# A limit on how many indirect DMAs from the GpSimd queue are under way, in the edge scatter of the layout phase and in the per-layer overflow gathers

A Trainium2 kernel in raw Bass, reviewed for correctness before it was run.

## The reference

~~~python
import numpy as np
import jax
import jax.numpy as jnp
def _softmax(x, axis=-1):
    return jax.nn.softmax(x, axis=axis)
def _gelu(x):
    return jax.nn.gelu(x, approximate=True)
def _silu(x):
    return jax.nn.silu(x)
def _sigmoid(x):
    return jax.nn.sigmoid(x)
def _layernorm(x, axis=-1, eps=1e-05):
    m = jnp.mean(x, axis=axis, keepdims=True)
    v = jnp.var(x, axis=axis, keepdims=True)
    return (x - m) / jnp.sqrt(v + eps)
def _scatter_add(tgt, idx, src, axis=0):
    return tgt.at[idx].add(src)
def _segment_sum(src, seg, n):
    return jax.ops.segment_sum(src, seg, n)
kernel_name = 'mk_gnn_preln_d1_gnn_r16_8da1f6'
def setup_inputs(seed: int=0):
    np.random.seed(seed)
    _w = jnp.asarray
    def _rec_inputs():
        import jax
        import jax.numpy as jnp
        _gk = jax.random.key(seed)
        x = -0.000202 + 1 * jax.random.normal(jax.random.fold_in(_gk, 1), (6250, 64), jnp.float32)
        _s = jax.random.randint(jax.random.fold_in(_gk, 2), (100000,), 0, 6250, jnp.int32)
        _d = jax.random.randint(jax.random.fold_in(_gk, 3), (100000,), 0, 6250, jnp.int32)
        _loop = jnp.arange(6250, dtype=jnp.int32)
        src = jnp.concatenate([_s, _d, _loop])
        dst = jnp.concatenate([_d, _s, _loop])
        _o = jnp.argsort(dst, stable=True)
        src = src[_o]
        dst = dst[_o]
        edge_attr_64 = -5.16925e-05 + 1.00005 * jax.random.normal(jax.random.fold_in(_gk, 11), (206250, 64), jnp.float32)
        return (x, src, dst, edge_attr_64)
    x, src, dst, edge_attr_64 = _rec_inputs()
    def _L0_gnn_setup():
        import jax, jax.numpy as jnp
        import numpy as np
        N = 6250
        E = 100000
        C = 64
        H = 64
        L = 4
        EPS_MSG = 1e-07
        LN_EPS = 1e-05
        def _layernorm(x, g, b):
            mu = jnp.mean(x, axis=-1, keepdims=True)
            var = jnp.mean(jnp.square(x - mu), axis=-1, keepdims=True)
            return (x - mu) * jax.lax.rsqrt(var + LN_EPS) * g + b
        def _genconv(h, edge_attr, src, dst, w1, b1, g1, bb1, w2, b2, t):
            msg = jax.nn.relu(h[src] + edge_attr) + EPS_MSG
            m = msg * t
            seg_max = jax.lax.stop_gradient(jax.ops.segment_max(m, dst, num_segments=N))
            ex = jnp.exp(m - seg_max[dst])
            denom = jax.ops.segment_sum(ex, dst, num_segments=N)
            alpha = ex / (denom[dst] + 1e-16)
            agg = jax.ops.segment_sum(msg * alpha, dst, num_segments=N)
            out = h + agg
            z = jax.nn.relu(_layernorm(out @ w1 + b1, g1, bb1))
            return z @ w2 + b2
        key = jax.random.key(seed)
        ks = jax.random.split(key, 16)
        s = 0.05
        return {'x': jax.random.normal(ks[0], (N, C), jnp.float32), 'edge_index': jax.random.randint(ks[1], (2, E), 0, N, jnp.int32), 'edge_attr': jax.random.normal(ks[2], (E, C), jnp.float32), 'enc_node_w': jax.random.normal(ks[3], (C, H), jnp.float32) * s, 'enc_node_b': jnp.zeros((H,), jnp.float32), 'enc_edge_w': jax.random.normal(ks[4], (C, H), jnp.float32) * s, 'enc_edge_b': jnp.zeros((H,), jnp.float32), 'ln_g': jnp.ones((L, H), jnp.float32), 'ln_b': jnp.zeros((L, H), jnp.float32), 'mlp1_w': jax.random.normal(ks[5], (L, H, 2 * H), jnp.float32) * s, 'mlp1_b': jnp.zeros((L, 2 * H), jnp.float32), 'mlp_ln_g': jnp.ones((L, 2 * H), jnp.float32), 'mlp_ln_b': jnp.zeros((L, 2 * H), jnp.float32), 'mlp2_w': jax.random.normal(ks[6], (L, 2 * H, H), jnp.float32) * s, 'mlp2_b': jnp.zeros((L, H), jnp.float32), 't': jnp.ones((L,), jnp.float32)}
    _L0_gnn_all = _L0_gnn_setup()
    _L0_gnn_in = {k: v for k, v in _L0_gnn_all.items() if k in ('enc_node_w', 'enc_node_b', 'enc_edge_w', 'enc_edge_b', 'ln_g', 'ln_b', 'mlp1_w', 'mlp1_b', 'mlp_ln_g', 'mlp_ln_b', 'mlp2_w', 'mlp2_b', 't')}
    del _L0_gnn_all
    return {'x': x, 'src': src, 'dst': dst, 'edge_attr_64': edge_attr_64, 'L0_gnn_enc_node_w': _L0_gnn_in['enc_node_w'], 'L0_gnn_enc_node_b': _L0_gnn_in['enc_node_b'], 'L0_gnn_enc_edge_w': _L0_gnn_in['enc_edge_w'], 'L0_gnn_enc_edge_b': _L0_gnn_in['enc_edge_b'], 'L0_gnn_ln_g': _L0_gnn_in['ln_g'], 'L0_gnn_ln_b': _L0_gnn_in['ln_b'], 'L0_gnn_mlp1_w': _L0_gnn_in['mlp1_w'], 'L0_gnn_mlp1_b': _L0_gnn_in['mlp1_b'], 'L0_gnn_mlp_ln_g': _L0_gnn_in['mlp_ln_g'], 'L0_gnn_mlp_ln_b': _L0_gnn_in['mlp_ln_b'], 'L0_gnn_mlp2_w': _L0_gnn_in['mlp2_w'], 'L0_gnn_mlp2_b': _L0_gnn_in['mlp2_b'], 'L0_gnn_t': _L0_gnn_in['t']}
def reference(x, src, dst, edge_attr_64, L0_gnn_enc_node_w, L0_gnn_enc_node_b, L0_gnn_enc_edge_w, L0_gnn_enc_edge_b, L0_gnn_ln_g, L0_gnn_ln_b, L0_gnn_mlp1_w, L0_gnn_mlp1_b, L0_gnn_mlp_ln_g, L0_gnn_mlp_ln_b, L0_gnn_mlp2_w, L0_gnn_mlp2_b, L0_gnn_t):
    import jax
    import jax.numpy as jnp
    def _L0_gnn_ref(x, edge_index, edge_attr, enc_node_w, enc_node_b, enc_edge_w, enc_edge_b, ln_g, ln_b, mlp1_w, mlp1_b, mlp_ln_g, mlp_ln_b, mlp2_w, mlp2_b, t):
        import jax, jax.numpy as jnp
        import numpy as np
        N = 6250
        E = 100000
        C = 64
        H = 64
        L = 4
        EPS_MSG = 1e-07
        LN_EPS = 1e-05
        def _layernorm(x, g, b):
            mu = jnp.mean(x, axis=-1, keepdims=True)
            var = jnp.mean(jnp.square(x - mu), axis=-1, keepdims=True)
            return (x - mu) * jax.lax.rsqrt(var + LN_EPS) * g + b
        def _genconv(h, edge_attr, src, dst, w1, b1, g1, bb1, w2, b2, t):
            msg = jax.nn.relu(h[src] + edge_attr) + EPS_MSG
            m = msg * t
            seg_max = jax.lax.stop_gradient(jax.ops.segment_max(m, dst, num_segments=N))
            ex = jnp.exp(m - seg_max[dst])
            denom = jax.ops.segment_sum(ex, dst, num_segments=N)
            alpha = ex / (denom[dst] + 1e-16)
            agg = jax.ops.segment_sum(msg * alpha, dst, num_segments=N)
            out = h + agg
            z = jax.nn.relu(_layernorm(out @ w1 + b1, g1, bb1))
            return z @ w2 + b2
        src, dst = (edge_index[0], edge_index[1])
        h = x @ enc_node_w + enc_node_b
        e = edge_attr @ enc_edge_w + enc_edge_b
        h = _genconv(h, e, src, dst, mlp1_w[0], mlp1_b[0], mlp_ln_g[0], mlp_ln_b[0], mlp2_w[0], mlp2_b[0], t[0])
        for i in range(1, L):
            z = jax.nn.relu(_layernorm(h, ln_g[i], ln_b[i]))
            h = h + _genconv(z, e, src, dst, mlp1_w[i], mlp1_b[i], mlp_ln_g[i], mlp_ln_b[i], mlp2_w[i], mlp2_b[i], t[i])
        return jax.nn.relu(_layernorm(h, ln_g[0], ln_b[0]))
    edge_index = jnp.stack([src, dst])
    h = jnp.maximum(_layernorm(x, axis=-1), 0.0)
    x = x + _L0_gnn_ref(h, edge_index, edge_attr_64, L0_gnn_enc_node_w, L0_gnn_enc_node_b, L0_gnn_enc_edge_w, L0_gnn_enc_edge_b, L0_gnn_ln_g, L0_gnn_ln_b, L0_gnn_mlp1_w, L0_gnn_mlp1_b, L0_gnn_mlp_ln_g, L0_gnn_mlp_ln_b, L0_gnn_mlp2_w, L0_gnn_mlp2_b, L0_gnn_t)
    return x
_drawn_inputs = setup_inputs
def setup_inputs(seed=0):
    import zlib
    import numpy as np
    out = dict(_drawn_inputs(seed))
    spreads = {'L0_gnn_enc_node_b': (0.0, 0.1),
     'L0_gnn_enc_edge_b': (0.0, 0.1),
     'L0_gnn_ln_g': (1.0, 0.2),
     'L0_gnn_ln_b': (0.0, 0.1),
     'L0_gnn_mlp1_b': (0.0, 0.1),
     'L0_gnn_mlp_ln_g': (1.0, 0.2),
     'L0_gnn_mlp_ln_b': (0.0, 0.1),
     'L0_gnn_mlp2_b': (0.0, 0.1),
     'L0_gnn_t': (1.0, 0.2)}
    factors = {}
    for name, (base, spread) in spreads.items():
        noise = np.random.default_rng([zlib.crc32(name.encode()), seed]).standard_normal(out[name].shape)
        drawn = base * np.exp(spread * noise) if base else spread * noise
        out[name] = jnp.asarray(drawn.astype(out[name].dtype))
    for name, factor in factors.items():
        out[name] = (out[name] * factor).astype(out[name].dtype)
    return out
~~~

## The kernel before

This version passed the check below.

Parts that the change does not touch are left out, as marked.

~~~python
from contextlib import ExitStack
import numpy as np
import concourse.bass as bass
from concourse import mybir
from concourse.alu_op_type import AluOpType as ALU
FP32 = mybir.dt.float32
BF16 = mybir.dt.bfloat16
I32 = mybir.dt.int32
ACT = mybir.ActivationFunctionType
AX = mybir.AxisListType
EPS_MSG = 1e-07
LN_EPS = 1e-05
NEG = -3.0e38
RSQRT_SEED = 0x5F3759DF
OVER = (36, 21, 20, 19, 18, 18, 17, 17, 16, 16, 16, 15, 15, 15, 15, 14, 14, 14, 14, 13, 13, 13, 13,
        12, 12, 12, 12, 12, 11, 11, 11, 11, 11, 10, 10, 10, 10, 9, 9, 9, 9, 8, 8, 8, 7, 7, 6, 6, 5)
EDGES = (64,) + (54,) * 2 + (52,) * 2 + (50,) * 4 + (48,) * 8 + (46,) * 8 + (44,) * 10 + (42,) * 14
SCATTERED = 14
BINS, SORT = 40, 7
assert max(OVER) < BINS - 1
EP_SLICES, EP_SLOTS = 3, 28
RING, GB_BLOCKS = 60, 6
class Shapes:
    def __init__(self, nodes, edges, layers):
        self.N, self.E, self.L = nodes, edges, layers
        self.mid = edges // 2
        self.b_tile = (self.mid - 64) // 128
        self.tiles = (-(-self.mid // 128), -(-edges // 128) - self.b_tile)
        self.blocks = -(-(max(self.tiles) + 1) // 8) * 2
        self.NT = 4 * self.blocks
        self.pairs = -(-(nodes // 2 + 60) // 128)
        self.NP = 128 * self.pairs
        self.ns_hi = nodes // 2 + 40
        self.ns_lo = nodes - self.ns_hi
        self.front = self.NP - self.ns_lo
        assert self.ns_lo >= 128 * (self.pairs - 1) and self.ns_hi + self.NP < nodes + 128
        self.RP = 2 * self.NP + 128
        self.ND = -(-nodes // 128)
        self.NN = 128 * self.ND
        assert self.ND == len(OVER) == len(EDGES) == 2 * self.pairs - 1
        self.singles = 23
        self.groups = [(b, 1) for b in range(self.singles)]
        self.groups += [(b, 2) for b in range(self.singles, self.ND, 2)]
        self.G = len(self.groups)
        self.ones = [sum(n for _, n in self.groups[:s]) for s in range(self.G + 1)]
        assert self.ones[-1] == self.ND and self.G == 36
        self.turn = self.ND // 2
        ends = [d // 2 if d % 2 else self.ND - 1 - d // 2 for d in range(self.ND)]
        self.sorted = ends[self.turn:] + ends[:self.turn]
        self.place = [self.sorted.index(b) for b in range(self.ND)]
        self.V = [OVER[b] for b in self.sorted]
        self.K = [EDGES[b] for b in self.sorted]
        self.S = [self.G + v for v in self.V]
        self.SP = max(self.S)
        self.voff = [sum(self.V[:d]) for d in range(self.ND + 1)]
        self.units = [(0,)] + [(d, d + 1) for d in range(1, self.ND, 2)]
        self.where = {d: (u, i) for u, ds in enumerate(self.units) for i, d in enumerate(ds)}
        self.RT = self.NN + 1
        self.TC = -(--(-edges // 128) // 127)
        self.CH = 128 * self.TC
        self.NC = -(-edges // 512)
        self.SB = -(-(edges + 64) // 2048)
        self.ring = RING
        self.gb_at, self.gb_after, end = [], {}, 0
        for d, v in enumerate(self.V):
            at = end if end + v <= self.ring else 0
            end = at + v
            held = [e for e in range(d) if max(at, self.gb_at[e]) < min(end, self.gb_at[e] + self.V[e])]
            self.gb_at.append(at)
            self.gb_after[d] = max(held + [d - GB_BLOCKS, -1])
            if d:
                self.gb_after[d] = max(self.gb_after[d], self.gb_after[d - 1])
        edges_of = [self.groups[s][0] for s in range(0, self.G, 8)] + [self.ND]
        self.parts = list(zip(edges_of, edges_of[1:]))
        self.at = [128 * sum(self.S[:d]) for d in range(self.ND + 1)]
        self.put = self.place[-SCATTERED:]
        rest = self.place[:-SCATTERED]
        self.matched = [(rest[0],)] + list(zip(rest[1::2], rest[2::2]))
        assert SCATTERED % 2 == 0 and len({self.K[d] for d in self.put}) == 1
PACK = {}
_at = 0
for _n, _w in (("w1", 256), ("w2", 64), ("b1", 256), ("b2", 128), ("g", 128),
               ("b", 128), ("g1", 1), ("bb1", 1), ("t", 1), ("flip", 1)):
    PACK[_n] = (_at, _at + _w)
    _at += _w
PACK_COLS = _at
CONST = {}
_at = 0
for _n, _w in (("ident", 128), ("iota", 128), ("be", 128), ("prow", 2),
               ("base", 36), ("full", 49), ("iota1", 128), ("we", 128), ("wn", 128), ("bn", 128), ("cen", 128),
               ("ms", 2), ("lower", 128), ("shift", 128), ("wrap", 128), ("node", 49),
               ("bins", BINS), ("at", 49), ("most_v", 49), ("most_k", 49), ("real", 49)):
    CONST[_n] = (_at, _at + _w)
    _at += _w
CONST_COLS = _at
KEEP_COLS = CONST["wn"][0]
class Count:
    def __init__(self, sem):
        self.sem, self.n = sem, 0
    def __call__(self, ins, by=1):
        ins.then_inc(self.sem, by)
        self.n += by
        return self.n
class Landed:
    def __init__(self, sem):
        self.sem, self.n = sem, 0
    def __call__(self, ins):
        ins.then_inc(self.sem, 16)
        self.n += 16
        return self.sem, self.n
def scratch(nc, S, T):
    def dram(name, shape, dt=FP32):
        T[name] = nc.dram_tensor(name, shape, dt, kind="Internal").ap()
# ... lines 114 to 123 left out
def build(nc, S, T):
    PE, VE, AE, GP, SP = nc.tensor, nc.vector, nc.scalar, nc.gpsimd, nc.sync
    ND, G = S.ND, S.G
    top = ExitStack()
    def sb(name, shape, dt=FP32, ctx=None):
        return (ctx or top).enter_context(nc.sbuf_tensor(name, shape, dt))
    with top:
        sems = [top.enter_context(nc.semaphore(f"m{i}")) for i in range(56)]
        assert [s.num for s in sems] == list(range(sems[0].num, sems[0].num + len(sems)))
        names = iter(sems)
        pe_s, ve_s, ae_s = (next(names) for _ in range(3))
# ... lines 135 to 150 left out
        bank = [top.enter_context(nc.psum_tensor(f"bank{i}", [128, 512], FP32)) for i in range(8)]
# ... lines 152 to 311 left out
        def prepare():
            P, V, A = fresh()
            W = S.CH + 128
            with ExitStack() as pc:
# ... lines 316 to 319 left out
                floats = sb("floats", [128, 2, W], FP32, pc)
                dc, sc = ints[:, 0, :], ints[:, 1, :]
                cell, run = floats[:, 0, :], floats[:, 1, :]
                sh = sb("sh", [128, W], I32, pc)
# ... lines 324 to 364 left out
                got_d = d_l(SP.dma_start(dc[:, :], bass.AP(dl, 0, [[S.CH, 128], [1, W]])))
                got_s = s_l(SP.dma_start(sc[:, :], bass.AP(T["sl2"].tensor, 0,
                                                           [[S.CH, 128], [1, W]])))
                c_l(AE.dma_start(cst[:, :], T["cst"][:, KEEP_COLS:CONST_COLS]))
# ... lines 369 to 402 left out
                for i, (g, n) in enumerate(groups):
# ... lines 404 to 415 left out
                    k_q[i] = A(AE.activation(xr[:, c0:c0 + w], bank[5 + i % 2][:, 0:w], ACT.Relu))
                variances(len(groups) - 1)
                to_counts, to_nodes, to_ranks = (S.SB * q // 100 for q in (60, 68, 90))
                encode_to(to_counts)
# ... lines 420 to 459 left out
                awaits(VE, got_s, got_d)
                k = V(VE.tensor_scalar(sh[:, :], sc[:, :], 7, None, ALU.logical_shift_right))
                vwait(k)
                k = V(VE.tensor_scalar(sh2, sh[:, :], float(S.singles), None, ALU.add))
# ... lines 464 to 473 left out
                N = S.CH + 64
# ... lines 475 to 481 left out
                for r in range(2, 63, 2):
                    two = []
                    for q in (r, r + 1):
                        if q < 63:
                            if q in k_or:
                                vwait(k_or[q])
                            two.append((q, as_far_back(q, eq[:, q % 2, :])))
                    next(counting, None)
                    for q, k_eq in two:
# ... lines 491 to 534 left out
                vwait(k)
                k_slot = V(VE.scalar_tensor_tensor(sh[:, 0:S.CH], sc[:, 128:W], 128.0,
                                                   same[:, 64:N], ALU.mult, ALU.add))
                V(VE.tensor_tensor(nb[:, :], c["bn"], be, ALU.add))
                VE.wait_ge(pe_s, k_v[len(groups) - 1])
                k = V(VE.tensor_scalar(mu[:, 0, :], bank[7][:, 0:n2], LN_EPS, None, ALU.add))
                k = straight(rsqrt_steps(V, mu[:, 0, :], mu[:, 1, :], mu[:, 2, :], mu[:, 3, :],
                                         mui[:, :], k))
                vwait(k)
                for i, (g, n) in enumerate(groups):
# ... lines 545 to 547 left out
                    k_m[i] = V(VE.tensor_tensor(
# ... lines 549 to 551 left out
                        ALU.mult))
                vwait(k_m[len(groups) - 1])
                k_zo = V(VE.tensor_tensor(zo[:, :, :], zs[:, :, :], nb[:, None, :].broadcast_to(
                    [128, S.pairs, 128]), ALU.add))
# ... lines 556 to 572 left out
                NB = BINS * ND
# ... lines 574 to 628 left out
                vwait(k)
                VE.wait_ge(ae_s, k_b[len(k_b) - 1])
                k = V(VE.tensor_tensor(scan, scan, before, ALU.add))
                vwait(k)
# ... lines 633 to 670 left out
                encoded = straight(encoding)
                VE.wait_ge(pe_s, k_put[len(k_put) - 1])
                k_srt = V(VE.tensor_copy(srt[:, :, :], bank[4][:, 0:4 * ND].rearrange(
                    "p (q c) -> p q c", c=4)))
# ... lines 675 to 700 left out
        def sorted_path():
            with ExitStack() as fc:
# ... lines 703 to 728 left out
                landed = {
                    "pack": Landed(pk_s), "oh": [Landed(s) for s in st_s[2:4]],
                    "zp": [Landed(s) for s in ld_s[0:len(S.parts)]],
                    "gb": [Landed(s) for s in (*gq_s[0:2], *gq_s[4:6], *gq_s[10:12])],
                    "rows": [Landed(s) for s in gq_s[2:4]], "xg": [Landed(s) for s in gq_s[6:8]],
# ... lines 734 to 738 left out
        def lay(z, npd, wri, dci, outi, ovi, yc):
            P, V, A = fresh()
            units = S.matched
            last = len(units) - 1
            K = [S.K[ds[0]] for ds in units]
            M = [S.S[ds[0]] for ds in units]
            KP, MP = ([len(ds) * v[u] for u, ds in enumerate(units)] for v in (K, M))
# ... lines 746 to 753 left out
            WIDE = 102
# ... lines 755 to 800 left out
            k = {n: {} for n in ("kc", "kct", "ev", "hot", "spread", "put", "code", "turn", "row",
                                 "eq", "split", "ptg", "pick")}
            at = {n: {} for n in ("cmb", "edge", "cell", "oh", "pcm", "prows", "sc", "row", "cb", "none")}
            n_fill, n_hot, n_rows = [0], [0], [0]
            eights = [list(range(a, min(a + 8, S.singles))) for a in range(0, S.singles, 8)]
# ... lines 806 to 876 left out
            def spread(u):
# ... lines 878 to 893 left out
                for i, a in enumerate(starts):
                    n, g = min(5, 128 - a), first + i
                    if i + 2 < len(starts):
                        slots(i + 2)
                    PE.wait_ge(ve_s, k["hot"][g])
# ... lines 899 to 961 left out
                at["cb"][n] = cb_l[r](SP.dma_start(cb[:, r, :], T["rowc"][r:r + 1].rearrange(
                    "o s i -> o (s i)").broadcast_to([128, 128 * G])))
                return n, d
            def compares(n, d):
                awaits(VE, at["cb"][n])
                for eight in eights:
                    wave = cb[:, n % 2, 128 * eight[0]:128 * (eight[-1] + 1)]
                    wide = S.groups[eight[0]][1]
                    part = max(i for i in range(3) if pieces[i] <= eight[0])
                    if eight[0] == pieces[part] and part in at["oh"]:
                        awaits(VE, at["oh"][part])
                    to = oh[:, 128 * S.ones[eight[0]]:128 * S.ones[eight[-1] + 1]]
                    if wide == 1:
                        q = V(VE.tensor_scalar(to, wave, prow[:, 0:1], None, ALU.is_equal))
                    else:
                        to = to.rearrange("p (a t i) -> p a t i", t=2, i=128)
                        for t in (0, 1):
                            q = V(VE.tensor_scalar(
                                to[:, :, t, :], wave.rearrange("p (a i) -> p a i", i=128),
                                prow[:, t:t + 1], None, ALU.is_equal))
                    k["eq"][n] = q
                    if eight[-1] + 1 == (pieces + [G])[part + 1]:
                        SP.wait_ge(ve_s, q)
                        a, b = (128 * S.ones[(pieces + [G])[part + i]] for i in (0, 1))
                        at["oh"][part] = oh_l[part](SP.dma_start(T["ohd"][d, :, a:b], oh[:, a:b]))
                    yield
            def matrices(u, puts):
                VE.wait_ge(ae_s, k["code"][u])
                blocks = units[u]
                ready = [rows(d, code[:, u % 2, M[u] * i:M[u] * i + S.S[d]])
                         for i, d in enumerate(blocks)]
                k["split"][u] = k["split", blocks[-1]]
                yield
                for j in puts:
                    yield from pick(j)
                    if len(ready) == 2:
                        yield from compares(*ready.pop(0))
                    ready.append(rows(S.put[j], pcode[:, 0:S.S[S.put[j]]]))
                    yield
                for r in ready:
                    yield from compares(*r)
            def fetch_half(j, h):
                if j:
                    awaits(GP, at["sc"][j - 1, h])
                d, start = S.put[j], (rpi, rph)[h]
                at["prows"][j, h] = pe_l[h](GP.indirect_dma_start(
                    prows[:, h, :], None, T["enc"],
                    bass.IndirectOffsetOnAxis(ap=start[:, d:d + 1], axis=0)))
            def fetch_slots(j):
                d = S.put[j]
                u, i = S.where[d]
                if j >= 2:
                    GP.wait_ge(ve_s, k["ptg"][j - 2])
                at["pcm"][j] = pcm_l[j % 2](GP.indirect_dma_start(
                    pcm[:, j % 2, :], None, T["slotd"],
                    bass.IndirectOffsetOnAxis(ap=rpi[:, d:d + 1], axis=0)))
                at["z"] = zg_l(GP.indirect_dma_start(
                    z[:, u, 64 * i:64 * i + 64], None, T["zraw"],
                    bass.IndirectOffsetOnAxis(ap=dci[:, d:d + 1], axis=0)))
            def targets(j):
                d, r = S.put[j], j % 2
                if j >= 2:
                    vwait(k["pick"][j - 2])
                    awaits(VE, at["sc"][j - 2, 1])
                q0 = V(VE.tensor_scalar(row0[:, 0:1], prow[:, 0:1], float(S.S[d]),
                                        float(S.at[d]), ALU.mult, ALU.add))
                q1 = V(VE.tensor_scalar(pval[:, :], iota[:, 0:KS], srt[:, d, 1:2], None,
                                        ALU.is_lt))
                awaits(VE, at["pcm"][j])
                q2 = V(VE.tensor_scalar(psl[:, 0, :], pcm[:, r, :], 127, None, ALU.bitwise_and))
                q3 = V(VE.tensor_scalar(psl[:, 1, :], pcm[:, r, :], 7, None,
                                        ALU.logical_shift_right))
                vwait(max(q0, q1, q2, k_waste))
                q = V(VE.scalar_tensor_tensor(pto[:, :], psl[:, 0, :], row0[:, 0:1], waste[:, :],
                                              ALU.add, ALU.subtract))
                V(VE.scalar_tensor_tensor(psk[:, r, :], psl[:, 0, :], 1.0, pval[:, :], ALU.add,
                                          ALU.mult))
                vwait(max(q3, q))
                V(VE.tensor_scalar(psr[:, r, :], psl[:, 1, :], 1.0, None, ALU.add))
                q = V(VE.tensor_tensor(pto[:, :], pto[:, :], pval[:, :], ALU.mult))
                vwait(q)
                k["ptg"][j] = V(VE.tensor_tensor(ptg[:, r, :], pto[:, :], waste[:, :], ALU.add))
                vwait(k["ptg"][j])
            def empty(j):
                d = S.put[j]
                cells = T["ecell"][S.at[d]:S.at[d + 1], :].rearrange("(p s) f -> p (s f)", p=128)
                for a in range(0, S.S[d], few):
                    b = min(a + few, S.S[d])
                    at["none"][j] = none_l[j % 2](SP.dma_start(cells[:, 64 * a:64 * b],
                                                               none[:, 0:64 * (b - a)]))
            def scattering():
                SP.wait_ge(ve_s, k_none)
                for j in (0, 1):
                    empty(j)
                fetch_slots(0)
                fetch_half(0, 0)
                fetch_half(0, 1)
                targets(0)
                for j in range(SCATTERED):
                    awaits(GP, at["none"][j])
                    if j + 1 < SCATTERED:
                        fetch_slots(j + 1)
                    for e in range(KS):
                        h = e // half
                        if e % half == 0:
                            awaits(GP, at["prows"][j, h])
                            GP.wait_ge(ve_s, k["ptg"][j])
                        a = 64 * (e % half)
                        at["sc"][j, h] = sc_l[h](GP.indirect_dma_start(
                            T["ecell"], bass.IndirectOffsetOnAxis(ap=ptg[:, j % 2, e:e + 1],
                                                                  axis=0),
                            prows[:, h, a:a + 64], None))
                        if e == 5 and j:
                            fetch_half(j, 1)
                        if e == half + 5 and j + 1 < SCATTERED:
                            fetch_half(j + 1, 0)
                            targets(j + 1)
                            if j + 2 < SCATTERED:
                                SP.wait_ge(ve_s, k["ptg"][j + 1])
                                empty(j + 2)
                        yield
            def pick(j):
                d, r = S.put[j], j % 2
                vwait(k["ptg"][j])
                if j:
                    vwait(k["split", S.put[j - 1]])
                for a in range(0, S.S[d], 6):
                    n = min(6, S.S[d] - a)
                    now = hit[:, 0:n * KS].rearrange("p (s k) -> p s k", k=KS)
                    if a:
                        vwait(q)
                    q = V(VE.tensor_tensor(
                        now, iota1[:, a:a + n][:, :, None].broadcast_to([128, n, KS]),
                        psk[:, r, :][:, None, :].broadcast_to([128, n, KS]), ALU.is_equal))
                    vwait(q)
                    q = V(VE.tensor_tensor(now, now, psr[:, r, :][:, None, :].broadcast_to(
                        [128, n, KS]), ALU.mult))
                    vwait(q)
                    q = V(VE.tensor_reduce(pcode[:, a:a + n], now, AX.X, ALU.add))
                    yield
                vwait(q)
                k["pick"][j] = q
            def two_to_one(many, few):
                done = object()
                while True:
                    left = [next(steps, done) for steps in (many, many, few)].count(done)
                    if left == 3:
                        return
                    for _ in range(3 - left):
                        yield
            scatters = scattering()
            each = -(-SCATTERED * KS // (2 * len(units)))
            def scatter(n):
                for _ in range(n):
                    next(scatters, None)
            GP.wait_ge(ve_s, max(k_z, k_rpi, k_dci, k_rph))
            fetch(0)
            fetch(1)
            turn_codes(0)
            for _ in turn_edges(0):
                pass
            steps = 26 + 1 + 16 + 64 // 5
            making, share = iter(()), 0.0
            owed, n_put = [0.0], 0
            def make():
                owed[0] += share
                while owed[0] >= 1:
                    owed[0] -= 1
                    next(making, None)
            for u in range(len(units)):
                for _ in spread(u):
                    make()
                scatter(each)
                ahead = iter(())
                if u < last:
                    turn_codes(u + 1)
                    ahead = turn_edges(u + 1)
                for _ in two_to_one(ahead, turn_back(u)):
                    make()
                scatter(each)
                if u + 2 <= last:
                    fetch(u + 2)
                for _ in making:
                    pass
                put = n_put < SCATTERED and n_put in k["ptg"]
                making = matrices(u, [n_put] if put else [])
                n_put += put
                share = 1.1 * (len(eights) * (len(units[u]) + put) + 9 * put + 1) / steps
            for _ in making:
                pass
            for _ in scatters:
                pass
            assert n_put == SCATTERED
            awaits(SP, *(at["cell"][u] for u in (last - 1, last)), *at["oh"].values(), at["z"],
                   *(at["sc"][SCATTERED - 1, h] for h in (0, 1)))
            vwait(V.n)
            clear_all()
        def layer(number, args, counts, landed, link):
            (oh, z, h, npd, wri, dci, outi, ovi, xb, gb, mx, cm, ds, nt, zb, zr,
             ep, xs) = args
            final = number == S.L - 1
            if number == 0:
                AE.preload_act_table_set("natural_log_exp_and_others")
            P, V, A = counts
            n_gp = 5
            xg = zr if final else None
            gps = bank[0:5]
            both, NA, NB = bank[5], bank[6][:, 0:256], bank[6][:, 256:512]
            top_x = bank[7][:, 0:128].rearrange("p (a f) -> p a f", a=2)
            pk_l, ohl_l, zp_l, ga_l, zs_l, xg_l, xl_l = (
                landed[n] for n in ("pack", "oh", "zp", "gb", "rows", "xg", "x"))
            from_rows, to_rows = T[f"ztab{number % 2}"], T[f"ztab{(number + 1) % 2}"]
            k = {n: {} for n in ("add", "pass", "over", "topx", "sub", "exp", "mul", "sums",
                                 "fold", "cm", "node")}
            at = {n: {} for n in ("x", "oh", "g", "xg")}
            def x_of(d, a, b):
                return xb[d % 2][:, 64 * a:64 * b]
            def half(t, a, b):
                return xs[:, 128 * a:128 * b].rearrange("p (q f t) -> p t q f", t=2, f=64)[:, t]
            def by_slot(t):
                return t.rearrange("p (q f) -> p q f", f=64)
            place = [(0, 0), (0, 8), (1, 0), (1, 8), (0, 16)]
            def halves(d):
                return -(-S.S[d] // 2), S.S[d] // 2
            def slices(d):
                cuts = []
                for t, m in enumerate(halves(d)):
                    n = -(-m // EP_SLOTS)
                    w = 4 * -(-m // (4 * n)) if n > 1 else m
                    cuts += [(t, a, min(m, a + w)) for a in range(0, m, w)]
                return cuts
            ring_of, ring_user = {}, []
            def ring(d, i):
                if (d, i) not in ring_of:
                    ring_of[d, i] = len(ring_user)
                    ring_user.append((d, i))
                return ring_of[d, i] % EP_SLICES
            def load_x(d):
                if d % 2 in link["x_free"]:
                    SP.wait_ge(ve_s, link["x_free"][d % 2])
                return xl_l[d % 2](SP.dma_start(
                    x_of(d, 0, S.S[d]), T["ecell"][S.at[d]:S.at[d + 1], :].rearrange(
                        "(p s) f -> p (s f)", p=128)))
            def load_oh(d):
                if d % 2 in link["oh_free"]:
                    SP.wait_ge(pe_s, link["oh_free"][d % 2])
                return ohl_l[d % 2](SP.dma_start(oh[:, d % 2, :], T["ohd"][d]))
            def gathers(d):
                if S.gb_after[d] >= 0:
                    GP.wait_ge(ve_s, k["over"][S.gb_after[d]])
                for v in range(S.V[d]):
                    i, c = S.voff[d] + v, 64 * (S.gb_at[d] + v)
                    at["g"][d] = ga_l[d % GB_BLOCKS](GP.indirect_dma_start(
                        gb[:, c:c + 64], None, from_rows,
                        bass.IndirectOffsetOnAxis(ap=ovi[:, i:i + 1], axis=0)))
            def passes(d, j):
                if j == 0:
                    awaits(PE, at["oh"][d])
                if d == 0:
                    awaits(PE, got_z[j])
                if (d, j) in before_pass:
                    PE.wait_ge(ve_s, before_pass[d, j])
                for s in range(8 * j, min(G, 8 * j + 8)):
                    b0, n = S.groups[s]
                    for b in range(b0, b0 + n):
                        at_oh = 128 * (S.ones[s] + b - b0)
                        for part in range(3):
                            q = PE.matmul(
                                gps[j % n_gp][:, 64 * (s % 8):64 * (s % 8) + 64],
                                oh[:, d % 2, at_oh:at_oh + 128],
                                zp[:, b, 64 * part:64 * part + 64],
                                start=(b == b0 and part == 0),
                                stop=(b == b0 + n - 1 and part == 2), skip_group_check=True)
                k["pass"][d, j] = link["oh_free"][d % 2] = P(q)
            before_pass = {}
            def add(d, j):
                if j == 0:
                    awaits(VE, at["x"][d])
                VE.wait_ge(pe_s, k["pass"][d, j])
                lo, hi = 8 * j, min(G, 8 * j + 8)
                if j == 0 and "read" in link:
                    vwait(link["read"])
                t, q = place[j]
                k["add"][d] = V(VE.tensor_tensor(
                    half(t, q, q + hi - lo), by_slot(gps[j % n_gp][:, 0:64 * (hi - lo)]),
                    by_slot(x_of(d, lo, hi)), ALU.add))
                nxt = (d, j + n_gp) if j + n_gp < JS else (d + 1, j % n_gp)
                before_pass[nxt] = k["add"][d]
            JS = -(-G // 8)
            def over(d):
                awaits(VE, at["g"][d])
                row = gb[:, 64 * S.gb_at[d]:64 * (S.gb_at[d] + S.V[d])]
                m = halves(d)[0] - 20
                for t, q, a, b in ((0, 20, 0, m), (1, 16, m, S.V[d])):
                    if b > a:
                        k["over"][d] = link["x_free"][d % 2] = V(VE.tensor_tensor(
                            half(t, q, q + b - a), by_slot(row[:, 64 * a:64 * b]),
                            by_slot(x_of(d, G + a, G + b)), ALU.add))
                if S.S[d] % 2:
                    m = halves(d)[1]
                    V(VE.memset(half(1, m, m + 1)[:, 0], 0.0))
            def most(d):
                vwait(V.n)
                top = mx[:, 64 * (d % 2):64 * (d % 2) + 64]
                if d >= 2:
                    VE.wait_ge(ae_s, k["cm"][d - 2])
                q = V(VE.tensor_reduce(top, xs[:, 0:128 * halves(d)[0]].rearrange(
                    "p (q f t) -> p f q t", t=2, f=64), AX.XY, ALU.max))
                yield
                vwait(q)
                q = k["topx"][d] = V(VE.tensor_scalar(top_x[:, d % 2, :], top, 0.0,
                                                      None, ALU.max))
                u, i = S.where[d]
                AE.wait_ge(ve_s, q)
                if u >= 2:
                    AE.wait_ge(ve_s, k["node", "den"][u - 2])
                q = A(AE.activation(cm[:, u % 2, i, :], top, ACT.Relu))
                AE.wait_ge(ae_s, q)
                q = A(AE.activation(cm[:, u % 2, i, :], cm[:, u % 2, i, :], ACT.Exp,
                                    scale=nt[:, 0:1]))
                AE.wait_ge(ae_s, q)
                k["cm"][d] = A(AE.activation(cm[:, u % 2, i, :], cm[:, u % 2, i, :],
                                             ACT.Identity, scale=npd[:, d:d + 1]))
            def sub(d, i):
                t, a, b = slices(d)[i]
                r = ring(d, i)
                n = ring_of[d, i]
                if n >= EP_SLICES:
                    VE.wait_ge(pe_s, k["sums"][ring_user[n - EP_SLICES]])
                vwait(k["topx"][d])
                k["sub"][d, i] = V(VE.scalar_tensor_tensor(
                    ep[:, r, 0:b - a, 64:128], half(t, a, b), 0.0,
                    top_x[:, d % 2, :][:, None, :].broadcast_to([128, b - a, 64]),
                    ALU.max, ALU.subtract))
                AE.wait_ge(ve_s, k["sub"][d, i])
                k["exp"][d, i] = A(AE.activation(ep[:, r, 0:b - a, 0:64],
                                                 ep[:, r, 0:b - a, 64:128], ACT.Exp,
                                                 scale=tcol))
            def mul(d, i):
                t, a, b = slices(d)[i]
                r = ring(d, i)
                VE.wait_ge(ae_s, k["exp"][d, i])
                k["mul"][d, i] = link["read"] = V(VE.scalar_tensor_tensor(
                    ep[:, r, 0:b - a, 64:128], half(t, a, b), 0.0, ep[:, r, 0:b - a, 0:64],
                    ALU.max, ALU.mult))
                PE.wait_ge(ve_s, k["mul"][d, i])
# ... lines 1308 to 1310 left out
                for c in range(a, b, 4):
                    w = 128 * min(4, b - c)
                    q = PE.matmul(both[:, 0:w], ident, rows[:, 128 * (c - a):128 * (c - a) + w],
                                  start=(i == 0 and c == a),
                                  stop=(i == len(slices(d)) - 1 and c + 4 >= b),
                                  skip_group_check=True)
                k["sums"][d, i] = P(q)
            def fold(d):
                u, i = S.where[d]
                VE.wait_ge(pe_s, k["sums"][d, len(slices(d)) - 1])
                if u >= 2:
                    vwait(k["node", "den"][u - 2])
# ... lines 1323 to 1328 left out
            def node_unit(u):
                blocks = S.units[u]
                D, Q = ds[:, u % 2, :, 0:64], ds[:, u % 2, :, 64:128]
                if len(blocks) == 1:
                    V(VE.memset(ds[:, u % 2, 1, :], 1.0))
                    V(VE.memset(cm[:, u % 2, 1, :], 0.0))
# ... lines 1335 to 1482 left out
            for d in range(ND):
# ... lines 1484 to 1489 left out
                ready = d and S.where[d - 1][0] != S.where[d][0]
                n = len(slices(d))
                for j in range(JS):
                    add(d, j)
# ... lines 1494 to 1536 left out
            fold(ND - 1)
            now.update(unit=node_unit(len(S.units) - 1), part=None)
            run_to("end")
            if not final:
                store_rows(len(S.units) - 1)
            if final:
                awaits(GP, *link["rows"].values())
# ... lines 1544 to 1546 left out
        def general_layers(gs):
            NP, NT = S.NP, S.NT
# ... lines 1549 to 1569 left out
            P, V, A = fresh()
# ... lines 1571 to 1659 left out
            def rows_written(n_io):
                for a in (0, 1):
                    SP.wait_ge(tb_s[a], 32 * len(range(a, n_io[0], 2)))
            def node_pair(j, cnt, row0, n_io):
                P, V, A = cnt
# ... lines 1665 to 1672 left out
                D, Q = ds[:, :, 0:64], ds[:, :, 64:128]
# ... lines 1674 to 1743 left out
            def general():
                with ExitStack() as gc:
# ... lines 1746 to 1764 left out
                    def one_tile(sweep, s, t):
                        P, V, A = fresh()
# ... lines 1767 to 1830 left out
            def put_out(V, parts):
                vwait(V.n)
                for a, b in parts:
# ... lines 1834 to 1844 left out
                    if a == last:
                        SP.wait_ge(o_s, 16 * (2 * len(out_parts) - 1))
            with nc.Fori(0, S.L) as number:
                SP.dma_start(pack[:, :], T["pack"][bass.ds(number, 1), :, :].rearrange(
# ... lines 1849 to 1851 left out
                P, V, A = fresh()
# ... lines 1853 to 1873 left out
def lay_out(S, a):
    N, E, NP, NT = S.N, S.E, S.NP, S.NT
# ... lines 1876 to 1946 left out
def kernel(**inputs):
# ... lines 1948 to 1950 left out
    S = Shapes(a["x"].shape[0], a["src"].shape[0], a["L0_gnn_t"].shape[0])
    laid = lay_out(S, a)
    nc = bacc.Bacc("TRN2", target_bir_lowering=False, num_devices=1)
    T = {k: nc.dram_tensor("in_" + k, list(v.shape), mybir.dt.from_np(v.dtype),
                           kind="ExternalInput").ap() for k, v in laid.items()}
    T["out"] = nc.dram_tensor("out_0", [S.front + S.NN, 64], FP32, kind="ExternalOutput").ap()
# ... lines 1957 to 1961 left out
~~~

## The change

The change caps the number of indirect DMAs that GpSimd has outstanding at `UNDER_WAY = 2`. Each issued scatter or gather is recorded in an `under_way` list with its semaphore and count. Before GpSimd issues another, it waits for the entry two places back, so the next transfer starts only when at most one is still moving. The data dependencies keep the waits they already had; the new ones only pace the queue.

~~~diff
--- before.py
+++ after.py
@@ -15,8 +15,9 @@
 OVER = (36, 21, 20, 19, 18, 18, 17, 17, 16, 16, 16, 15, 15, 15, 15, 14, 14, 14, 14, 13, 13, 13, 13,
         12, 12, 12, 12, 12, 11, 11, 11, 11, 11, 10, 10, 10, 10, 9, 9, 9, 9, 8, 8, 8, 7, 7, 6, 6, 5)
 EDGES = (64,) + (54,) * 2 + (52,) * 2 + (50,) * 4 + (48,) * 8 + (46,) * 8 + (44,) * 10 + (42,) * 14
 SCATTERED = 14
+UNDER_WAY = 2
 BINS, SORT = 40, 7
 assert max(OVER) < BINS - 1
 EP_SLICES, EP_SLOTS = 3, 28
 RING, GB_BLOCKS = 60, 6
@@ -1048,8 +1049,9 @@
                 for a in range(0, S.S[d], few):
                     b = min(a + few, S.S[d])
                     at["none"][j] = none_l[j % 2](SP.dma_start(cells[:, 64 * a:64 * b],
                                                                none[:, 0:64 * (b - a)]))
+            under_way = []
             def scattering():
                 SP.wait_ge(ve_s, k_none)
                 for j in (0, 1):
                     empty(j)
@@ -1066,12 +1068,15 @@
                         if e % half == 0:
                             awaits(GP, at["prows"][j, h])
                             GP.wait_ge(ve_s, k["ptg"][j])
                         a = 64 * (e % half)
+                        if len(under_way) >= UNDER_WAY:
+                            awaits(GP, under_way[-UNDER_WAY])
                         at["sc"][j, h] = sc_l[h](GP.indirect_dma_start(
                             T["ecell"], bass.IndirectOffsetOnAxis(ap=ptg[:, j % 2, e:e + 1],
                                                                   axis=0),
                             prows[:, h, a:a + 64], None))
+                        under_way.append(at["sc"][j, h])
                         if e == 5 and j:
                             fetch_half(j, 1)
                         if e == half + 5 and j + 1 < SCATTERED:
                             fetch_half(j + 1, 0)
@@ -1209,12 +1214,16 @@
             def gathers(d):
                 if S.gb_after[d] >= 0:
                     GP.wait_ge(ve_s, k["over"][S.gb_after[d]])
                 for v in range(S.V[d]):
+                    if len(under_way) >= UNDER_WAY:
+                        awaits(GP, under_way[-UNDER_WAY])
                     i, c = S.voff[d] + v, 64 * (S.gb_at[d] + v)
                     at["g"][d] = ga_l[d % GB_BLOCKS](GP.indirect_dma_start(
                         gb[:, c:c + 64], None, from_rows,
                         bass.IndirectOffsetOnAxis(ap=ovi[:, i:i + 1], axis=0)))
+                    under_way.append(at["g"][d])
+            under_way = []
             def passes(d, j):
                 if j == 0:
                     awaits(PE, at["oh"][d])
                 if d == 0:
~~~

## The check

The check is the build for the chip, then a run in the instruction-level simulator with its race detector on. The run must end, and the outputs must be finite and agree with the reference within bounds. The ways it can end:

A. it passes
B. a data race: two accesses to the same memory (SBUF, PSUM or DRAM) that nothing orders, a PSUM bank conflict among them
C. a semaphore race: a wait that different increments can meet, or an increment or clear that is not ordered with a wait and can change what the wait sees
D. deadlock or hang: instructions wait on each other for ever, whether the build finds the cycle, the simulator stops, or the run times out
E. NaN or inf turns up in an output or on the way
F. wrong values: finite, but they differ from the reference by more than the check allows
G. a read of memory that was never written or still holds another tile's data, or an access out of bounds
H. the build refuses the kernel: no space, an operand or instruction that the hardware rules do not allow, or a check of the builder such as low-precision accumulation
I. the chip stops the program with an error

## The review, before the run

**The new waits.** `Landed` keeps one running total per semaphore and returns `(sem, n)`. The added line is `awaits(GP, under_way[-UNDER_WAY])`, run before each issue and naming the second most recent DMA. When it executes, the most recent DMA is also in flight, usually on the same semaphore.

*Layout, j = 0, h = 0.* Scatters 0 and 1 are issued with no wait between them and carry counts 16 and 32 on `sc_l[0]`. Before scatter 2, GpSimd waits for `sc_l[0] >= 16`. Scatter 0's increments can meet that value, and so can scatter 1's, or a mixture of the two.

The Trainium skill's DMA page says that DMAs through one queue do not complete in order. It also says that with two in flight on one semaphore, a wait for the earlier total can pass before the earlier transfer has landed. The pattern repeats through each half. Only at a half boundary, when the two newest entries lie on `sc_l[0]` and `sc_l[1]`, is the wait unambiguous.

*Layers.* `ga_l[d % GB_BLOCKS]` gives all gathers of block d one semaphore. `V[d]` runs from 5 to 36, and `OVER` sums to 628 per layer. In block 0, the third gather waits for 16 while gathers 0 and 1 can both add to the count. The wait fixes neither which gather finished nor the depth of two.

**How the earlier code avoided this.**
- `awaits(GP, at["sc"][j - 1, h])` waits for the last total issued on that semaphore, so every increment is needed.
- `awaits(VE, at["sc"][j - 2, 1])` is safe because `fetch_half` made GpSimd observe that total before any later h = 1 scatter was issued.
- Gathers reuse a semaphore six blocks later. `gb_after` holds them until `k["over"]` of block d-6 at least, and VE awaited the full total of that block before `over`.
- `empty(j + 2)` waits for `k["ptg"][j + 1]`, which follows GpSimd's wait on `none[j]`.

In the paths shown, a total is awaited only when no unordered later increment can stand in for it. The added waits are the first to break that rule.

**Data hazards.** The new waits add ordering and remove none. `prows` is still guarded by `at["sc"]`, `ptg` by `k["ptg"]` and `at["sc"][j - 2, 1]`, and `gb` by `k["over"]`. An early pass of a new wait therefore corrupts nothing, and finite wrong values are unlikely.

**Deadlock.** GpSimd waits only on DMAs that it issued earlier, and whatever held them back was passed before issue. The named total is always reachable. No cycle was found.

**Scope and lifetime.** `under_way = []` in `lay` precedes the generator. In `layer` it follows `def gathers`, but before the block loop. The lists are local to each call, while `landed` totals persist across layers, so new counts continue from the right base. `clear_all()` follows the `lay` entries, and the layers do not reuse them.

**Indexing.** The length test guards `[-2]`. At most two transfers would be outstanding if each count named its own DMA.

**Build, shapes, numerics.** No buffer, shape, dtype, PSUM bank or arithmetic changes. No semaphore is added, and the extra waits are ordinary GpSimd waits. Uninitialised reads are unchanged.

**Least trusted place.** `awaits(GP, under_way[-UNDER_WAY])`, first in `scattering()` at j = 0, e = 2, and again in `gathers`. A pass would require the race detector to treat DMAs of one GpSimd queue as completing in order, or to check only memory accesses. The care taken with paired and sixfold semaphores elsewhere points the other way.

Chances: A 0.15, B 0.03, C 0.76, D 0.03, E 0.003, F 0.01, G 0.005, H 0.01, I 0.002.

Forecast: C

## The result

The version failed with a semaphore race.

~~~text
SemaphoreRace: Pool (I-3687) waits for semaphore $138 m38 >= 16, which can be met by Pool (I-3681) (incremented it to 16) and also by Pool (I-3684) (incremented it to 32): on hardware the wait may pass after either.
~~~

## The repair

A later version passed the same check. Against the failing version:

~~~diff
--- before.py
+++ after.py
@@ -10,19 +10,19 @@
 AX = mybir.AxisListType
 EPS_MSG = 1e-07
 LN_EPS = 1e-05
 NEG = -3.0e38
 RSQRT_SEED = 0x5F3759DF
 OVER = (36, 21, 20, 19, 18, 18, 17, 17, 16, 16, 16, 15, 15, 15, 15, 14, 14, 14, 14, 13, 13, 13, 13,
         12, 12, 12, 12, 12, 11, 11, 11, 11, 11, 10, 10, 10, 10, 9, 9, 9, 9, 8, 8, 8, 7, 7, 6, 6, 5)
 EDGES = (64,) + (54,) * 2 + (52,) * 2 + (50,) * 4 + (48,) * 8 + (46,) * 8 + (44,) * 10 + (42,) * 14
 SCATTERED = 14
-UNDER_WAY = 2
+AT_ONCE = 4
 BINS, SORT = 40, 7
 assert max(OVER) < BINS - 1
 EP_SLICES, EP_SLOTS = 3, 28
 RING, GB_BLOCKS = 60, 6
 class Shapes:
     def __init__(self, nodes, edges, layers):
         self.N, self.E, self.L = nodes, edges, layers
         self.mid = edges // 2
         self.b_tile = (self.mid - 64) // 128
@@ -1044,44 +1044,42 @@
                 k["ptg"][j] = V(VE.tensor_tensor(ptg[:, r, :], pto[:, :], waste[:, :], ALU.add))
                 vwait(k["ptg"][j])
             def empty(j):
                 d = S.put[j]
                 cells = T["ecell"][S.at[d]:S.at[d + 1], :].rearrange("(p s) f -> p (s f)", p=128)
                 for a in range(0, S.S[d], few):
                     b = min(a + few, S.S[d])
                     at["none"][j] = none_l[j % 2](SP.dma_start(cells[:, 64 * a:64 * b],
                                                                none[:, 0:64 * (b - a)]))
-            under_way = []
             def scattering():
                 SP.wait_ge(ve_s, k_none)
                 for j in (0, 1):
                     empty(j)
                 fetch_slots(0)
                 fetch_half(0, 0)
                 fetch_half(0, 1)
                 targets(0)
                 for j in range(SCATTERED):
                     awaits(GP, at["none"][j])
                     if j + 1 < SCATTERED:
                         fetch_slots(j + 1)
                     for e in range(KS):
                         h = e // half
                         if e % half == 0:
                             awaits(GP, at["prows"][j, h])
                             GP.wait_ge(ve_s, k["ptg"][j])
                         a = 64 * (e % half)
-                        if len(under_way) >= UNDER_WAY:
-                            awaits(GP, under_way[-UNDER_WAY])
+                        if e % half and e % half % AT_ONCE == 0:
+                            awaits(GP, at["sc"][j, h])
                         at["sc"][j, h] = sc_l[h](GP.indirect_dma_start(
                             T["ecell"], bass.IndirectOffsetOnAxis(ap=ptg[:, j % 2, e:e + 1],
                                                                   axis=0),
                             prows[:, h, a:a + 64], None))
-                        under_way.append(at["sc"][j, h])
                         if e == 5 and j:
                             fetch_half(j, 1)
                         if e == half + 5 and j + 1 < SCATTERED:
                             fetch_half(j + 1, 0)
                             targets(j + 1)
                             if j + 2 < SCATTERED:
                                 SP.wait_ge(ve_s, k["ptg"][j + 1])
                                 empty(j + 2)
                         yield
@@ -1209,26 +1207,24 @@
                         "(p s) f -> p (s f)", p=128)))
             def load_oh(d):
                 if d % 2 in link["oh_free"]:
                     SP.wait_ge(pe_s, link["oh_free"][d % 2])
                 return ohl_l[d % 2](SP.dma_start(oh[:, d % 2, :], T["ohd"][d]))
             def gathers(d):
                 if S.gb_after[d] >= 0:
                     GP.wait_ge(ve_s, k["over"][S.gb_after[d]])
                 for v in range(S.V[d]):
-                    if len(under_way) >= UNDER_WAY:
-                        awaits(GP, under_way[-UNDER_WAY])
+                    if v and v % AT_ONCE == 0:
+                        awaits(GP, at["g"][d])
                     i, c = S.voff[d] + v, 64 * (S.gb_at[d] + v)
                     at["g"][d] = ga_l[d % GB_BLOCKS](GP.indirect_dma_start(
                         gb[:, c:c + 64], None, from_rows,
                         bass.IndirectOffsetOnAxis(ap=ovi[:, i:i + 1], axis=0)))
-                    under_way.append(at["g"][d])
-            under_way = []
             def passes(d, j):
                 if j == 0:
                     awaits(PE, at["oh"][d])
                 if d == 0:
                     awaits(PE, got_z[j])
                 if (d, j) in before_pass:
                     PE.wait_ge(ve_s, before_pass[d, j])
                 for s in range(8 * j, min(G, 8 * j + 8)):
                     b0, n = S.groups[s]
~~~

## Which parts matter

Each of these was run through the same check:

- only the part of the repair at lines 1078 to 1078 (from `under_way.append(at["sc"][j, h])`) of the failing version: failed with a semaphore race, as before
- the repair without its part at lines 1053 to 1053 (from `under_way = []`) of the failing version: passed the check
- the repair without its part at lines 1224 to 1225 (from `under_way.append(at["g"][d])`) of the failing version: passed the check

## Why

**The fault.** The added line `awaits(GP, under_way[-UNDER_WAY])` waits for the second newest recorded DMA while the newest may still be in flight. Both usually add to the same semaphore. A `Landed` total identifies one DMA only if no later, unordered DMA on that semaphore can supply the same counts.

**How the message arises.** Take the layout phase at j = 0, h = 0:

- At e = 0 GpSimd issues a scatter on `sc_l[0]`. `Landed` returns 16.
- At e = 1 it issues another with no wait, because the list holds one entry. `Landed` returns 32.
- At e = 2 the list holds two entries, so GpSimd waits for `sc_l[0] >= 16`.

Nothing orders the two scatters. The wait can pass on the first, on the second, or on a mixture of their increments. The message has this shape: I-3681 takes the semaphore to 16, I-3684 takes it to 32, and I-3687 waits for 16.

The gathers do the same. All gathers of block d use `ga_l[d % GB_BLOCKS]`. In block 0 of the first layer the third gather waits for 16 after two have been issued, with totals 16 and 32.

**Which site was reported.** The message names m38, and the lines that map m38 to a counter are left out. Layout is the likelier source, because it fills the `ecell` and `ohd` that the layers read. The text does not prove it.

**The part runs.** Deleting only `under_way.append(at["sc"][j, h])` leaves the layout list empty, so the scatter wait is never emitted. That version still failed with a semaphore race, so the gather wait is faulty by itself. No run isolates the scatter wait, but the count above applies to it unchanged.

**The repair.** Two pairs of lines replace the old waits:

- `if e % half and e % half % AT_ONCE == 0:` with `awaits(GP, at["sc"][j, h])`
- `if v and v % AT_ONCE == 0:` with `awaits(GP, at["g"][d])`

Each names the last total issued on its semaphore. Every increment issued so far is needed to reach it, and GpSimd issues the next one only after the wait. No other DMA can stand in, so this is a cure and not a silencing of the check. The tests on `e % half` and `v` ensure that a DMA of that half or block has already been issued.

The limit changes in meaning. GpSimd now sends up to four, then waits for that semaphore to drain. It is not a strict cap across semaphores: by `OVER` and `S.sorted`, block 0 has ten gathers, so two may be outstanding when block 1 starts on another semaphore.

**Lines that do not matter.** The repair passed with `under_way = []` kept in `lay`. It also passed with `under_way.append(at["g"][d])` and the following `under_way = []` kept in `layer`. Once nothing reads the lists, they are dead bookkeeping. The scatter append would be equally unread if it were kept together with its list, though that was not run. The new constant's value of 4 is not shown to matter: draining after every two DMAs was not run.

## On a chip

The ambiguity is real on a chip: the Trainium skill's page "DMA: Bandwidth & Descriptors" says that with two DMAs in flight on one semaphore, a wait for the earlier total can pass before the earlier transfer has landed. In the code shown the new waits only pace GpSimd, and the older waits that guard `prows`, `ptg` and `gb` are unchanged, so an early pass would probably just allow more than two of the recorded DMAs in flight. This rests on that page and on the code; no run on a chip is shown.

## The review in hindsight

The forecast was right. The deciding step was to put numbers on the first wait: totals 16 and 32 both issued on `sc_l[0]`, then a wait for 16. The message reports those values. Comparing the new line with older waits such as `awaits(GP, at["sc"][j - 1, h])`, which name the last total issued, showed which rule the change broke.

The review also counted the gathers as a second site, and the run that deletes only the scatter append confirms that they race without the scatter wait. It kept the semaphore question apart from data hazards and deadlock, which explains why the letter is neither wrong values nor a hang. One line is loose: "At most two transfers would be outstanding" leaves out the indirect DMAs of `fetch_half` and `fetch_slots`, which `under_way` does not record.

## What to carry to other kernels

When a change limits how many DMAs are in flight, check which total each wait names. If a later DMA on the same semaphore has already been issued and nothing orders the two, a wait for the earlier total is ambiguous, even when both go through one queue. This repair waits for the last total issued on that semaphore, and the same engine issues the next DMA on it only after that wait; the skill's DMA page also advises one semaphore per in-flight slot. A wait that guards no data still has to be unambiguous to pass the check.
